# State-space convolution followed by a top-16 gated low-rank expert update

A Trainium2 kernel in raw Bass, and a series of changes to it. Each change is traced through the code, then its result is given.

The kernel walks `TILES` pairs of heads: it forms a convolution kernel from sines and exponentials, applies it by chunks with a carried state, then runs the masked result through a router and low-rank expert weights and adds the scaled product to rows of `x`. SP issues most loads and stores, ACT does the table functions and the high-part copies, DVE does the elementwise work and the low-part subtractions, and PE does the products and transposes. From `t = 2` on, a product is built from high and low parts; tiles 0 and 1 use the whole fp32 operands except in the down product, so `a_in` has to stay intact until `step(1)` has used it, after which `low_weights` replaces it in place by `a_lo`. Each engine has its own program; those of SP, ACT, DVE and PE unroll the first and last steps around a `Fori` loop, and counting semaphores, most with thresholds in `t`, are what order the engines.

## The inputs

The reference program's inputs, by name, type and shape:

~~~text
x: float32 [64, 64, 1024]
itok_B_8_3872: int32 [64]
L0_cond_log_dt: float32 [64]
L0_cond_C: float32 [64, 64, 2]
L0_cond_log_A_real: float32 [64, 64]
L0_cond_A_imag: float32 [64, 64]
L0_cond_D: float32 [64]
L0_ffn_A: float32 [64, 16, 1024]
L0_ffn_B: float32 [64, 1024, 16]
L0_ffn_Wr: float32 [64, 1024]
~~~

## The kernel

This version passes the check below. Parts that the changes do not touch are left out, as marked.

~~~python
from contextlib import ExitStack
import concourse.bass as bass
from concourse import mybir
P = 128
B, H, L = 64, 64, 1024
N = 64
E, R = 64, 16
D = L
ER = E * R
HT = P // B
TILES = H // HT
NC = L // P
NE = ER // P
EW = ER + E
HALF = 512
TOPK = 16
SCALING = 32.0 / 16
W = P + 2
FED = NC - 1
MIDDLE = 4
NS = FED * B
QUAD, PAIR = 32, 16
SWAP = [(i + PAIR) % QUAD for i in range(QUAD)]
PAD = P - 1
EXACT = 2
KROW = 2 * P
NEG = -3.0e38
F32 = mybir.dt.float32
F32R = mybir.dt.float32r
I32 = mybir.dt.int32
BF16 = mybir.dt.bfloat16
ALU = mybir.AluOpType
ACT = mybir.ActivationFunctionType
ROUND = 12582912.0
LOG2E = 1.4426950408889634
LN2_HI, LN2_LO = 0.693359375, -2.12194440e-4
INV_2PI = 0.15915494309189535
TWO_PI_1, TWO_PI_2, TWO_PI_3 = 6.28125, 0.0019350051879882812, 3.0199159819e-07
TWO_PI, PI = 6.2831850, 3.1415925
def build(nc, xt, x, length, parameters, a_t, b_t, wr_t, out):
    def rows(array, t, i):
        return bass.AP(array.tensor, t * (HT * L) + i * L, [[H * L, B], [1, L]])
    with ExitStack() as ctx:
        def sb(name, shape, dt=F32, where=ctx):
            return where.enter_context(nc.sbuf_tensor(name, shape, dt))
        def ps(name, shape):
            return ctx.enter_context(nc.psum_tensor(name, shape, F32))
        def sem(name):
            return ctx.enter_context(nc.semaphore(name))
        def in_place(name, shape):
            with ExitStack() as loaded:
                arrived = sb(name + "_in", shape, where=loaded)
            return arrived, sb(name + "_lo", shape, F32R)
        a_hi = sb("a_hi", [P, NC, EW], F32R)
        a_in, a_lo = in_place("a", [P, NC, EW])
        b_in, b_lo = in_place("b", [P, NE, D])
        xt_in = sb("xt_in", [P, HT, NC * B])
        t_hi, t_lo = sb("t_hi", [P, HT, P], F32R), sb("t_lo", [P, HT, P], F32R)
        args, turned = sb("args", [P, HT, 2, W]), sb("turned", [P, HT, 2, W])
        decay = sb("decay", [P, HT, W])
        powers = sb("powers", [P, HT, 2, W])
        out_raw = sb("out_raw", [P, HT, W])
        o_hi, o_lo = sb("o_hi", [P, HT, W], F32R), sb("o_lo", [P, HT, W], F32R)
        in_hi, in_lo = sb("in_hi", [P, HT, P], F32R), sb("in_lo", [P, HT, P], F32R)
        k_sb = sb("k_sb", [P, HT, KROW])
        z = sb("z", [P, FED, HT, B])
        swapped, part = sb("swapped", [P, HT, B]), sb("part", [P, HT, B])
        y_m = sb("y_m", [P, NC, P])
        y_hi, y_lo = sb("y_hi", [P, NC, P], F32R), sb("y_lo", [P, NC, P], F32R)
        x_in = sb("x_in", [P, D])
# ... lines 71 to 87 left out
        with ExitStack() as early:
            def scratch(name, shape, dt=F32):
                return sb(name, shape, dt, early)
            par = scratch("par", [P, 6, H])
            len_i, len_f = scratch("len_i", [P, B], I32), scratch("len_f", [P, B])
# ... lines 93 to 110 left out
        H_PARTS = [(turn_ps[:, 0, 0:EW - 768], 768, EW - 768, ER - 768),
# ... lines 112 to 118 left out
        ENDS = [(out_ps[:, 0, :], slice(0, HALF)), (out_ps[:, 1, 0:HALF // 2], slice(HALF, HALF + HALF // 2)),
                (h_ps[:, 0, 0:HALF // 2], slice(HALF + HALF // 2, D))]
        HALVES = [(out_ps[:, half, :], slice(half * HALF, (half + 1) * HALF)) for half in range(2)]
        s_par, s_len, s_xt, s_x, s_out, s_t = (sem(n) for n in ("s_par", "s_len", "s_xt", "s_x", "s_out", "s_t"))
        s_w = [sem(f"s_w{i}") for i in range(1 + NC + NE)]
        s_iota, s_ident, s_calc, s_zeroed = sem("s_iota"), sem("s_ident"), sem("s_calc"), sem("s_zeroed")
# ... lines 125 to 128 left out
        s_theta, s_whole, s_args, s_sine, s_decay, s_powers, s_other, s_raw = (
            sem(n) for n in ("s_theta", "s_whole", "s_args", "s_sine", "s_decay", "s_powers", "s_other", "s_raw"))
        s_ohi, s_olo, s_turned, s_inhi, s_inlo, s_kps, s_kcopy, s_kdone = (
            sem(n) for n in ("s_ohi", "s_olo", "s_turned", "s_inhi", "s_inlo", "s_kps", "s_kcopy", "s_kdone"))
        s_thi, s_tlo, s_xhi, s_xlo, s_near = (sem(n) for n in ("s_thi", "s_tlo", "s_xhi", "s_xlo", "s_near"))
        s_fed, s_first, s_swap, s_part, s_state, s_zhi, s_zlo = (
            sem(n) for n in ("s_fed", "s_first", "s_swap", "s_part", "s_state", "s_zhi", "s_zlo"))
        s_conv, s_ym, s_yhi, s_ylo = sem("s_conv"), sem("s_ym"), sem("s_yhi"), sem("s_ylo")
        s_router, s_negmax, s_rest, s_exp, s_passed, s_scale = (
            sem(n) for n in ("s_router", "s_negmax", "s_rest", "s_exp", "s_passed", "s_scale"))
        s_up, s_hg, s_turn, s_ghi, s_glo, s_down, s_o = (sem(n) for n in ("s_up", "s_hg", "s_turn", "s_ghi", "s_glo", "s_down", "s_o"))
        loads = [(wr_t, a_in[:, :, ER:EW], a_hi[:, :, ER:EW], a_lo[:, :, ER:EW])]
        loads += [(a_t[:, c, :], a_in[:, c, 0:ER], a_hi[:, c, 0:ER], a_lo[:, c, 0:ER]) for c in range(NC)]
        FIRST_B = len(loads)
        loads += [(b_t[:, c, :], b_in[:, c, :], b_hi[:, c, :], b_lo[:, c, :]) for c in range(NE)]
        EARLY = [FIRST_B + c for c in (4,)]
        MIDST = [FIRST_B + c for c in (5, 6, 7, 3, 2, 1, 0)]
        LATE = list(range(FIRST_B))
        HIGH = EARLY + MIDST + LATE
        FIRST, LOOP, END = -3, EXACT, TILES - 3
        block = ctx.enter_context(nc.Block())
        @block.sync
        def _(sp):
            def load_weights(i):
                source, arrived, _, _ = loads[i]
                sp.dma_start(arrived, source).then_inc(s_w[i], 16)
            def load_x(t):
                sp.dma_start(xt_in[:, :, :], xt[bass.ds(t, 1), :, :].rearrange("t p n -> (t p) n")).then_inc(s_xt, 16)
            def fetch_rows(t):
                for i in range(HT):
                    sp.dma_start(x_in[i * B:(i + 1) * B, :], rows(x, t, i)).then_inc(s_x, 16)
            def load_near(t):
                sp.wait_ge(s_near, t)
                sp.wait_ge(s_kdone, t + 1)
                for i in range(HT):
                    row = k_sb[i * B:i * B + 1, i, :]
                    shifted = bass.AP(row.tensor, row.offset, [[HT * KROW, 1], [1, P], [1, P]])
                    sp.dma_start(t_lo[:, i, :].bitcast(F32), shifted).then_inc(s_t, 16)
            for quad in range(P // QUAD):
                first = quad * QUAD
                sp.dma_start(par[first:first + PAIR, :, :], parameters[quad * PAIR:(quad + 1) * PAIR, :, :]).then_inc(s_par, 16)
            sp.dma_start(xt_in[:, :, :], xt[0, :, :]).then_inc(s_xt, 16)
            for i in EARLY:
                load_weights(i)
            for i in LATE[:5] + MIDST[:3] + LATE[5:] + MIDST[3:]:
                load_weights(i)
            fetch_rows(0)
            sp.wait_ge(s_near, 1)
            load_x(1)
            load_near(1)
            sp.wait_ge(s_near, 2)
            load_x(2)
            def step(t, prep=True, table=True, last=False):
                if table:
                    sp.wait_ge(s_xlo, t + 3 - EXACT)
                    load_x(t + 3)
                if prep:
                    load_near(t + 2)
                if last:
                    for n, (_, columns) in enumerate(ENDS):
                        sp.wait_ge(s_o, 2 * t + n + 1)
                        sp.dma_start(rows(out, t, 0)[:, columns], x_in[0:B, columns]).then_inc(s_out, 16)
                else:
                    sp.wait_ge(s_o, 2 * t + 2)
                    for i in range(HT):
                        sp.dma_start(rows(out, t, i), x_in[i * B:(i + 1) * B, :]).then_inc(s_out, 16)
                    sp.wait_ge(s_out, HT * (16 * t + 16))
                    fetch_rows(t + 1)
            for t in range(LOOP):
                step(t)
            with sp.Fori(LOOP, END) as t:
                step(t)
            step(TILES - 3, table=False)
            step(TILES - 2, prep=False, table=False)
            step(TILES - 1, prep=False, table=False, last=True)
            sp.wait_ge(s_out, 16 * HT * (TILES - 1 + len(ENDS)))
        @block.gpsimd
        def _(pool):
# ... lines 207 to 215 left out
            pool.affine_select(out=minus_f[:, :], in_=minus_f[:, :], compare_op=ALU.not_equal, fill=-1.0,
                               base=0, pattern=[[-1, P]], channel_multiplier=1).then_inc(s_minus, 1)
            pool.memset(k_sb[:, :, :], 0.0).then_inc(s_zeroed, 1)
        @block.scalar
        def _(act):
            def split_weights(i):
                act.wait_ge(s_w[i], 16)
                _, arrived, hi, _ = loads[i]
                act.activation(hi, arrived, ACT.Copy).then_inc(s_whi, 1)
            def low_weights(n):
                act.wait_ge(s_rest_ps, n + 1)
                _, _, _, lo = loads[EARLY[n]]
                for half in range(2):
                    act.activation(lo[:, half * HALF:(half + 1) * HALF], turn_ps[:, half, :], ACT.Copy).then_inc(s_blo, 1)
            def theta(t):
                if not (isinstance(t, int) and t == 0):
                    act.wait_ge(s_sine, t)
                for i in range(HT):
                    turn = turns[:, bass.ds(HT * t + i, 1)]
                    act.activation(args[:, i, 0, :], grid[:, :], ACT.Identity, scale=turn, bias=phase_own[:, :]).then_inc(s_theta, 1)
                    act.activation(args[:, i, 1, :], grid[:, :], ACT.Identity, scale=turn, bias=phase_other[:, :]).then_inc(s_theta, 1)
            def sines(t):
                act.wait_ge(s_args, t + 1)
                act.activation(turned[:, :, :, :], args[:, :, :, :], ACT.Sin, scale=TWO_PI).then_inc(s_sine, 1)
            def decays(t):
                if not (isinstance(t, int) and t == 0):
                    act.wait_ge(s_powers, t)
                for i in range(HT):
                    act.activation(decay[:, i, :], grid[:, :], ACT.Exp, scale=rates[:, bass.ds(HT * t + i, 1)]).then_inc(s_decay, 1)
            def high_out(t):
                act.wait_ge(s_raw, HT * t + HT)
                act.wait_ge(s_conv, HT * t)
                act.activation(o_hi[:, :, :], out_raw[:, :, :], ACT.Copy).then_inc(s_ohi, 1)
            def high_in(t):
                act.wait_ge(s_turned, t + 1)
                act.activation(in_hi[:, :, :], in_ps, ACT.Copy).then_inc(s_inhi, 1)
            def whole_in(t, source):
                act.wait_ge(s_turned, t + 1)
                act.activation(in_whole[:, :, :], source, ACT.Copy).then_inc(s_inhi, 1)
            def copy_k(t, source=k_ps):
                act.wait_ge(s_kps, t + 1)
                if isinstance(t, int) and t == 0:
                    act.wait_ge(s_zeroed, 1)
                else:
                    act.wait_ge(s_t, HT * 16 * t)
                act.activation(k_sb[:, :, PAD:PAD + P], source, ACT.Copy).then_inc(s_kcopy, 1)
            def high_near(t):
                act.wait_ge(s_t, HT * (16 * t + 16))
                act.activation(t_hi[:, :, :], t_lo[:, :, :].bitcast(F32), ACT.Copy).then_inc(s_thi, 1)
            def high_z(t):
                act.wait_ge(s_state, HT * (FED - 1) * (t + 1))
                act.activation(z_hi[:, :, :, :], z[:, :, :, :], ACT.Copy).then_inc(s_zhi, 1)
            def high_x(t):
                act.wait_ge(s_xt, 16 * t + 16)
                act.wait_ge(s_near, t)
                act.activation(xt_hi[:, :, :], xt_in[:, :, :], ACT.Copy).then_inc(s_xhi, 1)
            def high_y(t, i):
                act.wait_ge(s_ym, HT * t + i + 1)
                act.activation(y_hi[:, :, i * B:(i + 1) * B], y_m[:, :, i * B:(i + 1) * B], ACT.Copy).then_inc(s_yhi, 1)
            for quad in range(P // QUAD):
                first = quad * QUAD + PAIR
                act.dma_start(par[first:first + PAIR, :, :], parameters[quad * PAIR:(quad + 1) * PAIR, :, :]).then_inc(s_par, 16)
            act.wait_ge(s_rates, 1)
            act.activation(tanh_half[:, :], rates[:, :], ACT.Tanh, scale=0.5).then_inc(s_tanh, 1)
            decays(0)
            act.activation(far_decay[:, :], rates[:, :], ACT.Exp, scale=float(P)).then_inc(s_farwave, 1)
            act.wait_ge(s_turns, 1)
            act.activation(sin_half[:, :], turns[:, :], ACT.Sin, scale=PI).then_inc(s_sins, 1)
            act.activation(sin_full[:, :], turns[:, :], ACT.Sin, scale=TWO_PI).then_inc(s_sins, 1)
            theta(0)
            act.dma_start(len_i[:, :], length.partition_broadcast(P)).then_inc(s_len, 16)
            split_weights(EARLY[0])
            sines(0)
            whole_in(0, in_ps)
            copy_k(0)
            act.wait_ge(s_far, 1)
            act.activation(far_sin[:, :, :], far_turn[:, :, :], ACT.Sin, scale=TWO_PI).then_inc(s_farwave, 1)
            act.wait_ge(s_kdone, 1)
            for i in range(HT):
                row = k_sb[i * B:i * B + 1, i, :]
                shifted = bass.AP(row.tensor, row.offset, [[HT * KROW, 1], [1, P], [1, P]])
                act.dma_start(t_lo[:, i, :].bitcast(F32), shifted).then_inc(s_t, 16)
            theta(1)
            low_weights(0)
            for i in MIDST[:3]:
                split_weights(i)
            sines(1)
            decays(1)
            theta(2)
            for i in MIDST[3:]:
                split_weights(i)
            def step(t, conv=True, prep=True, table=True, first=False, last_table=False):
                if first:
                    whole_in(1, in_ps_1)
                act.wait_ge(s_negmax, t + 1)
                act.activation(exp_all[:, :], score_sb[:, :], ACT.Exp, bias=neg_max[:, :]).then_inc(s_exp, 1)
                act.wait_ge(s_rest, t + 1)
                act.activation(exp_rest[:, :], rest_b[:, :], ACT.Exp, bias=neg_max[:, :]).then_inc(s_exp, 1)
                if first:
                    copy_k(1, k_ps_1)
                    for i in LATE[:2]:
                        split_weights(i)
                elif conv:
                    high_near(t + 1)
                    high_z(t + 1)
                for n, bank in enumerate((1, 0)):
                    act.wait_ge(s_turn, 2 * t + n + 1)
                    act.activation(g_hi[:, 4 * bank:4 * bank + 4, :].rearrange("p c n -> p (c n)"), turn_ps[:, bank, :],
                                   ACT.Copy).then_inc(s_ghi, 1)
                if first:
                    decays(2)
                    sines(2)
                    theta(3)
                    for i in LATE[2:]:
                        split_weights(i)
                if prep:
                    high_out(t + 2)
                    high_in(t + 2)
                if conv and not first:
                    for i in range(HT):
                        high_y(t + 1, i)
                if prep:
                    high_x(t + 2)
                    copy_k(t + 2)
                if table:
                    sines(t + 3)
                    if not last_table:
                        theta(t + 4)
                    decays(t + 3)
            step(0, first=True)
            step(1)
            with act.Fori(LOOP, END - 1) as t:
                step(t)
            step(TILES - 4, last_table=True)
            step(TILES - 3, table=False)
            step(TILES - 2, prep=False, table=False)
            step(TILES - 1, conv=False, prep=False, table=False)
            for n, (_, columns) in enumerate(ENDS):
                act.wait_ge(s_o, 2 * (TILES - 1) + n + 1)
                act.dma_start(rows(out, TILES - 1, 1)[:, columns], x_in[B:HT * B, columns]).then_inc(s_out, 16)
        @block.vector
        def _(dve):
            calc = [0]
            def link(ins):
                calc[0] += 1
                ins.then_inc(s_calc, 1)
                dve.wait_ge(s_calc, calc[0])
            def mark(ins):
                calc[0] += 1
                ins.then_inc(s_calc, 1)
                return calc[0]
            def after(count):
                dve.wait_ge(s_calc, count)
            def exp_parts(v):
                k, r, q = (tmp[i][:, :, :] for i in range(3))
                link(dve.tensor_scalar(r, v, -87.0, 88.0, ALU.max, ALU.min))
                link(dve.tensor_scalar(k, r, LOG2E, ROUND, ALU.mult, ALU.add))
# ... lines 373 to 378 left out
                for coefficient in (1.0 / 120, 1.0 / 24, 1.0 / 6, 0.5, 1.0):
                    link(dve.scalar_tensor_tensor(out=q, in0=q, scalar=coefficient, in1=r, op0=ALU.add, op1=ALU.mult))
                return pow_i[:, :, :].bitcast(F32), q
            def arguments(t):
                dve.wait_ge(s_theta, 2 * HT * t + 2 * HT)
                dve.tensor_scalar(powers_tmp, args[:, :, :, :], ROUND, ROUND, ALU.add, ALU.subtract).then_inc(s_whole, 1)
                dve.wait_ge(s_whole, t + 1)
                dve.tensor_tensor(out=args[:, :, :, :], in0=args[:, :, :, :], in1=powers_tmp, op=ALU.subtract).then_inc(s_args, 1)
            def make_powers(t):
                dve.wait_ge(s_sine, t + 1)
                dve.wait_ge(s_decay, HT * t + HT)
                if isinstance(t, int) and 0 < t <= EXACT:
                    dve.wait_ge(s_inhi, t)
                dve.tensor_tensor(out=powers[:, :, :, :], in0=turned[:, :, :, :],
                                  in1=decay[:, :, :].unsqueeze(2).to_broadcast([P, HT, 2, W]), op=ALU.mult).then_inc(s_powers, 1)
            def out_factors(t):
                dve.wait_ge(s_powers, t + 1)
                if isinstance(t, int) and 0 < t <= EXACT:
                    dve.wait_ge(s_conv, HT * t)
                    dve.wait_ge(s_kps, t)
                for i in range(HT):
                    dve.tensor_scalar(out_raw[:, i, :], powers[:, i, 1, :], beta[:, bass.ds(HT * t + i, 1)], None,
                                      ALU.mult).then_inc(s_other, 1)
                for i in range(HT):
                    dve.wait_ge(s_other, HT * t + i + 1)
                    dve.scalar_tensor_tensor(out=out_raw[:, i, :], in0=powers[:, i, 0, :], scalar=alpha[:, bass.ds(HT * t + i, 1)],
                                             in1=out_raw[:, i, :], op0=ALU.mult, op1=ALU.add).then_inc(s_raw, 1)
            def low_out(t):
                dve.wait_ge(s_ohi, t + 1 - EXACT)
                dve.tensor_tensor(out=o_lo[:, :, :], in0=out_raw[:, :, :], in1=o_hi[:, :, :].bitcast(F32), op=ALU.subtract).then_inc(s_olo, 1)
            def low_in(t):
                dve.wait_ge(s_inhi, t + 1)
                dve.tensor_tensor(out=in_lo[:, :, :], in0=in_ps, in1=in_hi[:, :, :].bitcast(F32), op=ALU.subtract).then_inc(s_inlo, 1)
            def add_skip(t):
                dve.wait_ge(s_kcopy, t + 1)
                at_zero = k_sb[:, :, PAD]
                dve.tensor_tensor(out=at_zero, in0=at_zero, in1=skip[:, bass.ds(HT * t, HT)], op=ALU.add).then_inc(s_kdone, 1)
            def low_near(t):
                dve.wait_ge(s_thi, t + 1 - EXACT)
                dve.tensor_tensor(out=t_lo[:, :, :], in0=t_lo[:, :, :].bitcast(F32), in1=t_hi[:, :, :].bitcast(F32),
                                  op=ALU.subtract).then_inc(s_tlo, 1)
            def low_x(t):
                dve.wait_ge(s_xhi, t + 1 - EXACT)
                dve.tensor_tensor(out=xt_lo[:, :, :], in0=xt_in[:, :, :], in1=xt_hi[:, :, :].bitcast(F32),
                                  op=ALU.subtract).then_inc(s_xlo, 1)
            def first_states(t):
                if isinstance(t, int) and 0 < t <= EXACT:
                    dve.wait_ge(s_conv, HT * t)
                for i in range(HT):
                    dve.wait_ge(s_fed, HT * t + i + 1)
                    dve.tensor_copy(z[:, 0, i, :], conv_ps[i][:, 0:B]).then_inc(s_first, 1)
                dve.wait_ge(s_first, HT * t + HT)
            def states(t, chunks):
                n, moves = HT * t, FED - 1
                for c in chunks:
                    for i in range(HT):
                        if c > 1 and i == 0:
                            dve.wait_ge(s_state, moves * n + HT * (c - 1))
                        dve.scalar_tensor_tensor(out=part[:, i, :], in0=z[:, c - 1, i, :], scalar=step_own[:, bass.ds(n + i, 1)],
                                                 in1=conv_ps[i][:, c * B:(c + 1) * B], op0=ALU.mult, op1=ALU.add).then_inc(s_part, 1)
                    dve.stream_shuffle(swapped[:, :, :], z[:, c - 1, :, :], SWAP).then_inc(s_swap, 1)
                    dve.wait_ge(s_part, moves * n + HT * c)
                    for i in range(HT):
                        if i == 0:
                            dve.wait_ge(s_swap, moves * t + c)
                        dve.scalar_tensor_tensor(out=z[:, c, i, :], in0=swapped[:, i, :], scalar=step_other[:, bass.ds(n + i, 1)],
                                                 in1=part[:, i, :], op0=ALU.mult, op1=ALU.add).then_inc(s_state, 1)
            def low_z(t):
                dve.wait_ge(s_zhi, t + 1 - EXACT)
                dve.tensor_tensor(out=z_lo[:, :, :, :], in0=z[:, :, :, :], in1=z_hi[:, :, :, :].bitcast(F32), op=ALU.subtract).then_inc(s_zlo, 1)
            def mask_y(t, i):
                dve.wait_ge(s_conv, HT * t + i + 1)
                dve.tensor_tensor(out=y_m[:, :, i * B:(i + 1) * B], in0=conv_ps[i][:, :].rearrange("p (c b) -> p c b", b=B),
                                  in1=mask[:, :, :], op=ALU.mult).then_inc(s_ym, 1)
            def mask_first(n):
                chunks = slice(n * (NC // 2), (n + 1) * (NC // 2))
                dve.wait_ge(s_conv0 if n == 0 else s_conv, HT)
                for i in range(HT):
                    dve.tensor_tensor(out=y_m[:, chunks, i * B:(i + 1) * B], in0=conv_0[n][:, i, :, :],
                                             in1=mask[:, chunks, :], op=ALU.mult).then_inc(s_ym0 if n == 0 else s_ym, 1)
            def low_y(t, i):
                head = slice(i * B, (i + 1) * B)
                dve.wait_ge(s_yhi, HT * (t - EXACT) + i + 1)
                dve.tensor_tensor(out=y_lo[:, :, head], in0=y_m[:, :, head], in1=y_hi[:, :, head].bitcast(F32),
                                  op=ALU.subtract).then_inc(s_ylo, 1)
            def low_weights(i):
                dve.wait_ge(s_whi, HIGH.index(i) + 1)
                _, arrived, hi, lo = loads[i]
                dve.tensor_tensor(out=lo, in0=arrived, in1=hi.bitcast(F32), op=ALU.subtract).then_inc(s_wlo, 1)
# ... lines 468 to 525 left out
            fraction = mark(dve.scalar_tensor_tensor(out=fi[:, :], in0=whole[:, 0, :], scalar=-1.0, in1=whole[:, 1, :], op0=ALU.mult, op1=ALU.subtract))
            arguments(0)
            after(fraction)
            dve.tensor_tensor(out=fr[:, :], in0=fr[:, :], in1=den, op=ALU.mult)
# ... lines 530 to 561 left out
            states(0, range(4, FED))
            arguments(1)
            mask_first(1)
            for i in MIDST[:3]:
                low_weights(i)
            make_powers(1)
            out_factors(1)
            for i in MIDST[3:5]:
                low_weights(i)
            def gate(t):
                dve.wait_ge(s_up, 3 * t + 1)
# ... lines 573 to 583 left out
            def gates_of(t):
                dve.wait_ge(s_exp, 2 * t + 2)
                dve.scalar_tensor_tensor(out=gates[:, :], in0=exp_all[:, :], scalar=1.0, in1=exp_rest[:, :], op0=ALU.mult,
                                         op1=ALU.subtract, accum_out=gate_sum[:, 0:1]).then_inc(s_router, 1)
                dve.wait_ge(s_router, 6 * t + 5)
            def sum_gates():
                dve.tensor_scalar(gate_sum[:, 1:2], gate_sum[:, 0:1], 1.0 / SCALING, None, ALU.mult).then_inc(s_router, 1)
            def gate_part(t, n):
                psum, c0, _, width = H_PARTS[n]
                k0, k1 = c0 // R, (c0 + width) // R
                if n:
                    dve.wait_ge(s_up, 3 * t + n + 1)
                dve.tensor_tensor(out=hg[:, c0:c0 + width].rearrange("p (e r) -> p e r", r=R),
                                  in0=psum[:, 0:width].rearrange("p (e r) -> p e r", r=R),
                                  in1=gates[:, k0:k1].unsqueeze(2).to_broadcast([P, k1 - k0, R]), op=ALU.mult).then_inc(s_hg, 1)
            def low_gated(t, n):
                bank = 1 - n
                dve.wait_ge(s_ghi, 2 * t + n + 1)
                dve.tensor_tensor(out=g_lo[:, 4 * bank:4 * bank + 4, :].rearrange("p c n -> p (c n)"), in0=turn_ps[:, bank, :],
                                  in1=g_hi[:, 4 * bank:4 * bank + 4, :].rearrange("p c n -> p (c n)").bitcast(F32),
                                  op=ALU.subtract).then_inc(s_glo, 1)
            def scale_of(t):
                dve.wait_ge(s_router, 6 * t + 6)
                dve.reciprocal(gate_scale[:, :], gate_sum[:, 1:2]).then_inc(s_scale, 1)
                dve.wait_ge(s_scale, t + 1)
                dve.wait_ge(s_x, HT * (16 * t + 16))
            def add_rows(t, n, pieces=HALVES):
                psum, columns = pieces[n]
                dve.wait_ge(s_down, 2 * t + n + 1)
                dve.scalar_tensor_tensor(out=x_in[:, columns], in0=psum, scalar=gate_scale[:, :],
                                         in1=x_in[:, columns], op0=ALU.mult, op1=ALU.add).then_inc(s_o, 1)
            def first_step():
                gate(0)
                gates_of(0)
                gate_part(0, 0)
                gate_part(0, 1)
                sum_gates()
                arguments(2)
                low_weights(MIDST[5])
                first_states(1)
                states(1, range(1, 2))
                add_skip(1)
                low_weights(MIDST[6])
                gate_part(0, 2)
                low_gated(0, 0)
                states(1, range(2, 4))
                low_gated(0, 1)
                states(1, range(4, FED))
                make_powers(2)
                out_factors(2)
                for i in range(HT):
                    mask_y(1, i)
                low_in(2)
                low_out(2)
                low_x(2)
                scale_of(0)
                add_rows(0, 0)
                arguments(3)
                add_skip(2)
                add_rows(0, 1)
            def step(t, conv=True, prep=True, table=True, weights=(), last=False):
                if conv:
                    first_states(t + 1)
                    states(t + 1, range(1, MIDDLE))
                gate(t)
                if conv:
                    states(t + 1, range(MIDDLE, FED))
                gates_of(t)
                gate_part(t, 0)
                gate_part(t, 1)
                if conv:
                    low_near(t + 1)
                    low_z(t + 1)
                sum_gates()
                gate_part(t, 2)
                if prep:
                    make_powers(t + 2)
                    out_factors(t + 2)
                low_gated(t, 0)
                low_gated(t, 1)
                if conv:
                    for i in range(HT):
                        mask_y(t + 1, i)
                if prep:
                    low_out(t + 2)
                    low_in(t + 2)
                for i in weights[:4]:
                    low_weights(i)
                if conv:
                    for i in range(HT):
                        low_y(t + 1, i)
                if prep:
                    low_x(t + 2)
                for i in weights[4:]:
                    low_weights(i)
                if table:
                    arguments(t + 3)
                scale_of(t)
                if last:
                    for n in range(len(ENDS)):
                        add_rows(t, n, ENDS)
                    return
                add_rows(t, 0)
                if prep:
                    add_skip(t + 2)
                add_rows(t, 1)
            first_step()
            step(1, weights=LATE)
            with dve.Fori(LOOP, END) as t:
                step(t)
            step(TILES - 3, table=False)
            step(TILES - 2, prep=False, table=False)
            step(TILES - 1, conv=False, prep=False, table=False, last=True)
        @block.tensor
        def _(pe):
            def whole_b(n):
                _, arrived, hi, _ = loads[EARLY[n]]
                pe.wait_ge(s_whi, n + 1)
                for half in range(2):
                    columns = slice(half * HALF, (half + 1) * HALF)
                    pe.matmul(turn_ps[:, half, :], ident[:, :], arrived[:, columns], start=True, stop=False)
                    last = pe.matmul(turn_ps[:, half, :], minus[:, :], hi[:, columns], start=False, stop=True)
                last.then_inc(s_rest_ps, 1)
            def turn_in(t, target=in_ps):
                pe.wait_ge(s_powers, t + 1)
                for i in range(HT):
                    last = pe.transpose(target[:, i, :], powers[:, i, 0, 0:P], ident[:, :])
                last.then_inc(s_turned, 1)
            def kernel_row(t):
                pe.wait_ge(s_olo, t + 1 - EXACT)
                pe.matmul(k_ps, real[:, :], o_hi[:, :, 0:P], start=True, stop=False)
                pe.matmul(k_ps, real[:, :], o_lo[:, :, 0:P], start=False, stop=True).then_inc(s_kps, 1)
            def whole_row(t, target):
                pe.wait_ge(s_raw, HT * t + HT)
                pe.matmul(target, real[:, :].bitcast(F32), out_raw[:, :, 0:P], start=True, stop=True).then_inc(s_kps, 1)
            def feed(t):
                pe.wait_ge(s_inlo, t + 1 - EXACT)
                pe.wait_ge(s_xlo, t + 1 - EXACT)
                pe.wait_ge(s_ym, HT * t)
                for i in range(HT):
                    fed = conv_ps[i][:, 0:NS]
                    pe.matmul(fed, in_hi[:, i, :], xt_hi[:, i, 0:NS], start=True, stop=False)
                    pe.matmul(fed, in_hi[:, i, :], xt_lo[:, i, 0:NS], start=False, stop=False)
                    pe.matmul(fed, in_lo[:, i, :], xt_hi[:, i, 0:NS], start=False, stop=True).then_inc(s_fed, 1)
            def whole_feed(t):
                pe.wait_ge(s_inhi, t + 1)
                pe.wait_ge(s_xt, 16 * t + 16)
                if t:
                    pe.wait_ge(s_part, HT * (FED - 1) * t)
                for i in range(HT):
                    pe.matmul(conv_ps[i][:, 0:NS], in_whole[:, i, :], xt_in[:, i, 0:NS], start=True, stop=True).then_inc(s_fed, 1)
            def near(t):
                pe.wait_ge(s_tlo, t + 1 - EXACT)
                pe.wait_ge(s_part, HT * (FED - 1) * (t + 1))
                for i in range(HT):
                    pe.matmul(conv_ps[i][:, :], t_hi[:, i, :], xt_hi[:, i, :], start=True, stop=False)
                    pe.matmul(conv_ps[i][:, :], t_hi[:, i, :], xt_lo[:, i, :], start=False, stop=False)
                    last = pe.matmul(conv_ps[i][:, :], t_lo[:, i, :], xt_hi[:, i, :], start=False, stop=False)
                last.then_inc(s_near, 1)
            def from_states(t):
                pe.wait_ge(s_zlo, t + 1 - EXACT)
                for i in range(HT):
                    later = conv_ps[i][:, B:NC * B].rearrange("p (c b) -> p c b", b=B)
                    pe.matmul(later, o_hi[:, i, 1:P + 1], z_hi[:, :, i, :], start=False, stop=False)
                    pe.matmul(later, o_hi[:, i, 1:P + 1], z_lo[:, :, i, :], start=False, stop=False)
                    pe.matmul(later, o_lo[:, i, 1:P + 1], z_hi[:, :, i, :], start=False, stop=True).then_inc(s_conv, 1)
            def whole_near_0(n):
                columns = slice(n * HALF // 2, (n + 1) * HALF // 2)
                for i in range(HT):
                    last = pe.matmul(conv_0[n][:, i, :, :], t_lo[:, i, :].bitcast(F32), xt_in[:, i, columns],
                                     start=i == 0, stop=False, skip_group_check=True)
                return last
            def whole_from_states_0(n):
                first, end = (1, NC // 2) if n == 0 else (NC // 2, NC)
                pe.wait_ge(s_state, HT * (end - 2))
                for i in range(HT):
                    later = conv_0[n][:, i, first - n * (NC // 2):, :]
                    pe.matmul(later, out_raw[:, i, 1:P + 1], z[:, first - 1:end - 1, i, :], start=False, stop=i == HT - 1,
                              skip_group_check=True).then_inc(s_conv0 if n == 0 else s_conv, 1)
            def whole_conv(t):
                pe.wait_ge(s_t, HT * (16 * t + 16))
                pe.wait_ge(s_part, HT * (FED - 1) * (t + 1))
                for i in range(HT):
                    last = pe.matmul(conv_ps[i][:, :], t_lo[:, i, :].bitcast(F32), xt_in[:, i, :], start=True, stop=False)
                last.then_inc(s_near, 1)
                pe.wait_ge(s_state, HT * (FED - 1) * (t + 1))
                for i in range(HT):
                    later = conv_ps[i][:, B:NC * B].rearrange("p (c b) -> p c b", b=B)
                    pe.matmul(later, out_raw[:, i, 1:P + 1], z[:, :, i, :], start=False, stop=True).then_inc(s_conv, 1)
            def product_high(o, hi, w_hi, w_lo, columns, order, first=False):
                for c in order:
                    for moving in (w_hi, w_lo):
                        pe.matmul(o, hi[:, c, :], moving[:, c, columns], start=first and c == order[0] and moving is w_hi, stop=False)
            def product_low(o, lo, w_hi, columns, order):
                for c in order:
                    last = pe.matmul(o, lo[:, c, :], w_hi[:, c, columns], start=False, stop=c == order[-1])
                return last
            def whole_product(n, c):
                o, c0, width, _ = H_PARTS[n]
                return pe.matmul(o, y_m[:, c, :], a_in[:, c, c0:c0 + width], start=c == 0, stop=c == NC - 1)
            def up(t, conv):
                for n, (o, c0, width, _) in enumerate(H_PARTS):
                    if n == 1 and conv:
                        pe.wait_ge(s_kcopy, t + 2)
                    product_high(o, y_hi, a_hi, a_lo, slice(c0, c0 + width), range(NC), first=True)
                    if n == 0:
                        pe.wait_ge(s_ylo, HT * (t - EXACT) + HT)
                    product_low(o, y_lo, a_hi, slice(c0, c0 + width), range(NC)).then_inc(s_up, 1)
            def turn_hg(blocks):
                for c in blocks:
                    last = pe.transpose(turn_ps[:, c // 4, (c % 4) * P:(c % 4 + 1) * P], hg[:, c * P:(c + 1) * P], ident[:, :])
                return last
            def down_high(half, order, first=False):
                product_high(out_ps[:, half, :], g_hi, b_hi, b_lo, slice(half * HALF, (half + 1) * HALF), order, first)
            def down_low(half):
                product_low(out_ps[:, half, :], g_lo, b_hi, slice(half * HALF, (half + 1) * HALF), (4, 5, 6, 7, 0, 1, 2, 3)).then_inc(s_down, 1)
            def first_step():
# ... lines 801 to 830 left out
                pe.wait_ge(s_ghi, 2)
                pe.wait_ge(s_wlo, len(MIDST))
                down_high(0, (0, 1, 2, 3))
                pe.wait_ge(s_glo, 2)
# ... lines 835 to 841 left out
            def step(t, conv=True, prep=True, whole=False):
                pe.wait_ge(s_glo, 2 * t)
                if whole:
                    pe.wait_ge(s_ym, HT * t + HT)
                    pe.wait_ge(s_kcopy, t + 2)
                    for n in range(len(H_PARTS)):
                        for c in range(NC):
                            last = whole_product(n, c)
                        last.then_inc(s_up, 1)
                else:
                    pe.wait_ge(s_yhi, HT * (t - EXACT) + HT)
                    up(t, conv)
                pe.wait_ge(s_hg, 3 * t + 2)
                turn_hg((7, 6, 5, 4)).then_inc(s_turn, 1)
                if conv:
                    near(t + 1)
                pe.wait_ge(s_hg, 3 * t + 3)
                turn_hg((3, 2, 1, 0)).then_inc(s_turn, 1)
                if conv:
                    from_states(t + 1)
                if prep:
                    turn_in(t + 2)
                pe.wait_ge(s_ghi, 2 * t + 1)
                pe.wait_ge(s_o, 2 * t)
                for half in range(2):
                    down_high(half, (4, 5, 6, 7), first=True)
                pe.wait_ge(s_ghi, 2 * t + 2)
                down_high(0, (0, 1, 2, 3))
                pe.wait_ge(s_glo, 2 * t + 2)
                down_low(0)
                if prep:
                    kernel_row(t + 2)
                down_high(1, (0, 1, 2, 3))
                down_low(1)
                if prep:
                    feed(t + 2)
# ... lines 878 to 906 left out
            whole_b(0)
            pe.wait_ge(s_t, 16 * HT)
            whole_near_0(0)
            whole_from_states_0(0)
            whole_near_0(1).then_inc(s_near, 1)
            first_step()
            step(1, whole=True)
            pe.wait_ge(s_wlo, len(MIDST) + len(LATE))
            with pe.Fori(LOOP, END) as t:
                step(t)
# ... lines 917 to 919 left out
def kernel(x, itok_B_8_3872, L0_cond_log_dt, L0_cond_C, L0_cond_log_A_real, L0_cond_A_imag, L0_cond_D,
# ... lines 921 to 946 left out
    args = {name: nc.dram_tensor(f"in_{name}", a.shape, mybir.dt.from_np(a.dtype), kind="ExternalInput").ap()
            for name, a in arrays.items()}
    out = nc.dram_tensor("out", (B, H, L), F32, kind="ExternalOutput").ap()
# ... lines 950 to 953 left out
~~~

## The check

Each version is built for the chip and then run in the instruction-level simulator with its race detector on. The run must end, and the outputs must be finite and agree with the reference within bounds. A version can fail by a data race (a PSUM bank conflict among them), a semaphore race, a deadlock, NaN or inf, wrong values, a read of memory that it has not written, or a refusal by the build. The simulator fills memory that was never written with NaN and refuses most reads of bytes that still belong to an earlier tile.

## Change 1, to the kernel above

This one passes the check and is taken as given; a later change starts from it.

~~~diff
--- before.py
+++ after.py
@@ -40,6 +40,9 @@
 def build(nc, xt, x, length, parameters, a_t, b_t, wr_t, out):
     def rows(array, t, i):
         return bass.AP(array.tensor, t * (HT * L) + i * L, [[H * L, B], [1, L]])
+    def shifted_rows(i):
+        row = k_sb[i * B:i * B + 1, i, :]
+        return bass.AP(row.tensor, row.offset, [[HT * KROW, 1], [1, P], [1, P]])
     with ExitStack() as ctx:
         def sb(name, shape, dt=F32, where=ctx):
             return where.enter_context(nc.sbuf_tensor(name, shape, dt))
@@ -170,11 +173,17 @@
             sp.dma_start(xt_in[:, :, :], xt[0, :, :]).then_inc(s_xt, 16)
             for i in EARLY:
                 load_weights(i)
-            for i in LATE[:5] + MIDST[:3] + LATE[5:] + MIDST[3:]:
+            for i in range(7):
+                load_weights(i)
+            sp.wait_ge(s_kdone, 1)
+            sp.dma_start(t_lo[:, 0, :].bitcast(F32), shifted_rows(0)).then_inc(s_t, 16)
+            for i in MIDST[:3] + LATE[7:]:
+                load_weights(i)
+            sp.wait_ge(s_near, 1)
+            load_x(1)
+            for i in MIDST[3:]:
                 load_weights(i)
             fetch_rows(0)
-            sp.wait_ge(s_near, 1)
-            load_x(1)
             load_near(1)
             sp.wait_ge(s_near, 2)
             load_x(2)
@@ -291,10 +300,7 @@
             act.wait_ge(s_far, 1)
             act.activation(far_sin[:, :, :], far_turn[:, :, :], ACT.Sin, scale=TWO_PI).then_inc(s_farwave, 1)
             act.wait_ge(s_kdone, 1)
-            for i in range(HT):
-                row = k_sb[i * B:i * B + 1, i, :]
-                shifted = bass.AP(row.tensor, row.offset, [[HT * KROW, 1], [1, P], [1, P]])
-                act.dma_start(t_lo[:, i, :].bitcast(F32), shifted).then_inc(s_t, 16)
+            act.dma_start(t_lo[:, 1, :].bitcast(F32), shifted_rows(1)).then_inc(s_t, 16)
             theta(1)
             low_weights(0)
             for i in MIDST[:3]:
@@ -319,6 +325,9 @@
                     high_near(t + 1)
                     high_z(t + 1)
                 for n, bank in enumerate((1, 0)):
+                    if first and n == 1:
+                        for i in LATE[2:5]:
+                            split_weights(i)
                     act.wait_ge(s_turn, 2 * t + n + 1)
                     act.activation(g_hi[:, 4 * bank:4 * bank + 4, :].rearrange("p c n -> p (c n)"), turn_ps[:, bank, :],
                                    ACT.Copy).then_inc(s_ghi, 1)
@@ -326,8 +335,6 @@
                     decays(2)
                     sines(2)
                     theta(3)
-                    for i in LATE[2:]:
-                        split_weights(i)
                 if prep:
                     high_out(t + 2)
                     high_in(t + 2)
@@ -342,6 +349,9 @@
                     if not last_table:
                         theta(t + 4)
                     decays(t + 3)
+                if first:
+                    for i in LATE[5:]:
+                        split_weights(i)
             step(0, first=True)
             step(1)
             with act.Fori(LOOP, END - 1) as t:
@@ -618,7 +628,6 @@
                 gate_part(0, 0)
                 gate_part(0, 1)
                 sum_gates()
-                arguments(2)
                 low_weights(MIDST[5])
                 first_states(1)
                 states(1, range(1, 2))
@@ -629,15 +638,16 @@
                 states(1, range(2, 4))
                 low_gated(0, 1)
                 states(1, range(4, FED))
+                arguments(2)
+                scale_of(0)
+                add_rows(0, 0)
                 make_powers(2)
                 out_factors(2)
                 for i in range(HT):
                     mask_y(1, i)
+                low_out(2)
                 low_in(2)
-                low_out(2)
                 low_x(2)
-                scale_of(0)
-                add_rows(0, 0)
                 arguments(3)
                 add_skip(2)
                 add_rows(0, 1)
~~~

## Change 2, on top of change 1

This one passes the check and is taken as given; some later changes start from it.

~~~diff
--- before.py
+++ after.py
@@ -164,9 +164,7 @@
                 sp.wait_ge(s_near, t)
                 sp.wait_ge(s_kdone, t + 1)
                 for i in range(HT):
-                    row = k_sb[i * B:i * B + 1, i, :]
-                    shifted = bass.AP(row.tensor, row.offset, [[HT * KROW, 1], [1, P], [1, P]])
-                    sp.dma_start(t_lo[:, i, :].bitcast(F32), shifted).then_inc(s_t, 16)
+                    sp.dma_start(t_lo[:, i, :].bitcast(F32), shifted_rows(i)).then_inc(s_t, 16)
             for quad in range(P // QUAD):
                 first = quad * QUAD
                 sp.dma_start(par[first:first + PAIR, :, :], parameters[quad * PAIR:(quad + 1) * PAIR, :, :]).then_inc(s_par, 16)
~~~

## Change 3, on top of change 2

~~~diff
--- before.py
+++ after.py
@@ -333,6 +333,8 @@
                     decays(2)
                     sines(2)
                     theta(3)
+                    for i in LATE[2:]:
+                        split_weights(i)
                 if prep:
                     high_out(t + 2)
                     high_in(t + 2)
@@ -347,9 +349,6 @@
                     if not last_table:
                         theta(t + 4)
                     decays(t + 3)
-                if first:
-                    for i in LATE[5:]:
-                        split_weights(i)
             step(0, first=True)
             step(1)
             with act.Fori(LOOP, END - 1) as t:
~~~

The change puts a split of `LATE[2:]` after `theta(3)` in ACT's first step and removes the split of `LATE[5:]` at that step's end, leaving the `LATE[2:5]` split between the turned copies. Two things are to be checked: whether every `a_hi` slice is written before `low_weights` reads it under its `s_whi` wait, and whether every split reads `a_in` before `a_lo` overwrites it.

ACT raises `s_whi` once for `EARLY`, 7 times for `MIDST`, twice for `LATE[:2]` and 3 times for `LATE[2:5]`, which makes 13. The new loop supplies counts 14 to 20. `low_weights(5)` waits for 14, and the fourteenth split is the repeat of load 2; load 5 comes seventeenth. The threshold alone does not cover `LATE[5:]`. However, DVE subtracts `LATE` only in `step(1, weights=LATE)`, after `gates_of(1)` has waited for `s_exp` 4. Counts 3 and 4 come from ACT's `step(1)`, behind every split. The Trainium skill's page "PSUM — Partial Sum Buffer" calls ScalarE's queue strict FIFO and has attached increments fire on completion, so every `a_hi` slice is written by then.

`in_place` gives `a_lo` the bytes of `a_in`. The `LATE` parts of `a_lo` are written by those same DVE calls, so the 12 `LATE` splits have read `a_in` first.

The moved splits wait only on `s_w`. SP queues loads 7 and 8 behind `sp.wait_ge(s_kdone, 1)`, a count that ACT has itself already waited for, so no circle arises.

Verdict: it passes the check.

Result: the version passed the check.

## Change 4, on top of change 2

~~~diff
--- before.py
+++ after.py
@@ -663,6 +663,8 @@
                     low_near(t + 1)
                     low_z(t + 1)
                 sum_gates()
+                for i in weights[:1]:
+                    low_weights(i)
                 gate_part(t, 2)
                 if prep:
                     make_powers(t + 2)
~~~

The change adds a `low_weights` call for `weights[:1]` between `sum_gates()` and `gate_part(t, 2)` in DVE's `step`, leaving the later weight loops as they are. Two things are to be checked: whether `a_in` holds the loaded weights each time `low_weights` subtracts `a_hi` from it, and whether PE's final `s_wlo` wait implies that every `LATE` slice of `a_lo` is written.

`in_place` frees `a_in` before it allocates `a_lo`, so both names cover the same bytes and `low_weights` replaces the weights it reads. Only `step(1, weights=LATE)` passes weights. `weights[:1]` is load 0, the router slice `a_in[:, :, ER:EW]`. The added call stands after `gate_part(1, 1)`, which waits for `s_up` 5; `H_PARTS[0]`, columns 768 to 1087, was finished at 4. That call writes `a_lo[:, :, ER:EW]`.

Further down, `for i in weights[:4]` starts with load 0 again. Its `s_whi` threshold of 9 is already met, so the call goes through and reads `a_in[:, :, ER:EW]` over bytes that now belong to `a_lo`. The read is refused. On a chip the slice would become the weight minus twice its high part.

`s_wlo` is wrong too. `MIDST` gives 7, the added call 1 and the two loops 9, in all 17, while PE waits for 16. That count is reached after load 7, with `a_lo[:, 7, 0:ER]` still holding raw weights. The repeated load 0 is count 9, so its read comes first.

Verdict: it reads memory that it has not written, or goes out of bounds.

Result: the version read memory that it had not written, or went out of bounds.

~~~text
RuntimeError: Attempt to read data for sbuf tensor a_in (id: 7) accessed memory that's potentially conflicting with
  - a_lo (line 48, 
~~~

## Change 5, on top of change 2

~~~diff
--- before.py
+++ after.py
@@ -323,9 +323,6 @@
                     high_near(t + 1)
                     high_z(t + 1)
                 for n, bank in enumerate((1, 0)):
-                    if first and n == 1:
-                        for i in LATE[2:5]:
-                            split_weights(i)
                     act.wait_ge(s_turn, 2 * t + n + 1)
                     act.activation(g_hi[:, 4 * bank:4 * bank + 4, :].rearrange("p c n -> p (c n)"), turn_ps[:, bank, :],
                                    ACT.Copy).then_inc(s_ghi, 1)
~~~

The change removes the split of `LATE[2:5]` that ACT's first step performs before its second `turn_ps` copy. Two things are to be checked: whether `s_whi` reaches `HIGH.index(i) + 1` for every `i` that `low_weights` waits on, and whether every `LATE` slice of `a_hi` is written before `low_weights` and `product_high` read it.

With the loop gone, ACT calls `split_weights` once for `EARLY`, 7 times for `MIDST`, twice for `LATE[:2]` and 4 times for `LATE[5:]`, so `s_whi` ends at 14. `low_weights` waits for `HIGH.index(i) + 1`, which runs from 9 to 17 over loads 0 to 8. Loads 6, 7 and 8 wait for 15, 16 and 17, counts that are never reached.

Loads 2, 3 and 4 are the slices `a_hi[:, 1, 0:ER]` to `a_hi[:, 3, 0:ER]`, and their split was the removed loop. The router split writes only columns `ER:EW`, so it does not touch them. In `step(1, weights=LATE)` DVE's third call under `weights[:4]` is `low_weights(2)`, which waits for `s_whi` 11. The eleventh increment now belongs to load 5, so the wait passes and the subtraction reads `a_hi[:, 1, 0:ER]`, which nothing has filled.

That read of unwritten `a_hi` comes before the missing counts matter, because load 6, the first call that would wait for ever, lies in the later loop `weights[4:]`. `product_high` reads `a_hi` only after `s_wlo` 16, which is not reached.

Verdict: it reads memory that it has not written, or goes out of bounds.

Result: the version read memory that it had not written, or went out of bounds.

~~~text
RuntimeError: Attempt to read data for sbuf tensor a_hi (id: 6) accessed memory that's uninitialized
~~~

## Change 6, to the kernel above

~~~diff
--- before.py
+++ after.py
@@ -319,6 +319,9 @@
                     high_near(t + 1)
                     high_z(t + 1)
                 for n, bank in enumerate((1, 0)):
+                    if first and n == 1:
+                        for i in LATE[2:5]:
+                            split_weights(i)
                     act.wait_ge(s_turn, 2 * t + n + 1)
                     act.activation(g_hi[:, 4 * bank:4 * bank + 4, :].rearrange("p c n -> p (c n)"), turn_ps[:, bank, :],
                                    ACT.Copy).then_inc(s_ghi, 1)
@@ -326,8 +329,6 @@
                     decays(2)
                     sines(2)
                     theta(3)
-                    for i in LATE[2:]:
-                        split_weights(i)
                 if prep:
                     high_out(t + 2)
                     high_in(t + 2)
@@ -342,6 +343,9 @@
                     if not last_table:
                         theta(t + 4)
                     decays(t + 3)
+                if first:
+                    for i in LATE[5:]:
+                        split_weights(i)
             step(0, first=True)
             step(1)
             with act.Fori(LOOP, END - 1) as t:
@@ -618,7 +622,6 @@
                 gate_part(0, 0)
                 gate_part(0, 1)
                 sum_gates()
-                arguments(2)
                 low_weights(MIDST[5])
                 first_states(1)
                 states(1, range(1, 2))
~~~

The change moves ACT's splits of `LATE[2:5]` ahead of the second `turn_ps` copy and of `LATE[5:]` to the first step's end, and removes `arguments(2)` from DVE's `first_step`. Two things are to be checked: whether the `s_whi` increments still follow the order of `HIGH`, and whether `s_args` reaches the count that `sines(2)` needs before `make_powers(2)` waits on `s_sine`.

ACT's splits run `EARLY`, `MIDST`, `LATE[:2]`, `LATE[2:5]`, `LATE[5:]`, which is the order of `HIGH`, so counts 1 to 17 still name the slices that `low_weights` expects. The last four stand at the end of `step(0, first=True)`, behind `sines(2)`.

Each `arguments` call adds 1 to `s_args`. `arguments(0)` and `arguments(1)` bring it to 2. In `first_step` the remaining call is `arguments(3)`, which stands below `make_powers(2)`. ACT passes `decays(2)`, which needs `s_powers` 2, and stops in `sines(2)` at `act.wait_ge(s_args, t + 1)`, a wait for 3. `s_sine` therefore stays at 2, from `sines(0)` and `sines(1)`.

DVE stops in `make_powers(2)`, whose first wait is for `s_sine` 3. The next increment of `s_args` lies behind that wait on the same engine, so ACT and DVE hold each other. `s_powers` stays at 2, and `turn_in(2)` on PE waits for 3 as well.

A second fault is never reached: `arguments(3)`, as the third call, makes only the third increment of `s_whole` before its own wait for 4.

Verdict: it deadlocks.

Result: the version deadlocked.

~~~text
DeadlockException: Deadlock detected!
simulate(): machine quiescent with 45 timeline(s) still parked — deadlock:
  core 0 I-1672: parked on DeviceAcquire { device: Engine { engine: PE, component: WAIT_STAGE }, role: OTHER, parts: DeviceParts { mask: 65535, mode: 0 } }
  core 0 I-1672: parked on SemWait { wait: SyncWait { sync_type: semaphore, id: 146, ant_name: Some("s_powers"), wait_mode: sem_ge_imm, wait_value: Some(3), wait_reg: None }, receive_overhead_ns: 29 }
  core 0 I-1673: parked on DeviceAcquire { device: Engine { engine: PE, component: WAIT_STAGE }, role: OTHER, parts: DeviceParts { mask: 65535, mode: 0 } }
  core 0 I-1674: parked on DeviceAcquire { device: Engine { engine: PE, component: WAIT_STAGE }, role: OTHER, parts: DeviceParts { mask: 65535, mode: 0 } }
[cut]
~~~

## Change 7, on top of change 2

~~~diff
--- before.py
+++ after.py
@@ -333,6 +333,8 @@
                     decays(2)
                     sines(2)
                     theta(3)
+                    for i in LATE[2:]:
+                        split_weights(i)
                 if prep:
                     high_out(t + 2)
                     high_in(t + 2)
~~~

The change adds a split of `LATE[2:]` after `theta(3)` in ACT's first step, keeping the `LATE[2:5]` and `LATE[5:]` splits on either side of it. Two things are to be checked: whether every split of `LATE[5:]` reads `a_in` before `low_weights` overwrites it with `a_lo`, and whether each `s_whi` threshold in `low_weights` implies that its `a_hi` slice is written.

ACT now splits `LATE[5:]` twice in `step(0, first=True)`, once after `theta(3)` and once at the end, and `LATE[2:5]` twice as well. `in_place` puts `a_lo` on the bytes of `a_in`, and the `LATE` slices are overwritten by DVE in `step(1, weights=LATE)`, after `gates_of(1)` has waited for `s_exp` 4. ACT's `step(0)` raises `s_exp` to 2; counts 3 and 4 are the exponentials of ACT's `step(1)`, which follow all 16 `LATE` splits. By the Trainium skill's page "PSUM — Partial Sum Buffer", ScalarE's queue is strict FIFO and an attached increment fires on completion, so all those reads of `a_in` are over.

`s_whi` stands at 13 after the first `LATE[2:5]`, at 20 after the added loop and at 24 at the end. The thresholds of loads 5 to 8 are 14 to 17, while their first splits are counts 17 to 20, so these thresholds alone do not imply the slices. The `s_exp` wait does, since it precedes every `LATE` subtraction. Repeated splits rewrite `a_hi` with the same values, and `pe.wait_ge(s_wlo, len(MIDST) + len(LATE))` still counts 7 + 9 subtractions.

Verdict: it passes the check.

Result: the version passed the check.
